# A change to a kernel

A Trainium2 kernel in Tile for eight cores. Each change is traced through the code before it is run; then its result is given, and at the end why.

## The inputs

From the reference program:

~~~python
kernel_name = 'mk_flamingo_gated_d1_seqx_r4_f37d0c'
~~~

The reference program's inputs, by name, type and shape, before any split over the cores:

~~~text
x: bfloat16 [32, 128, 256]
ctx_1024: bfloat16 [32, 128, 256]
g_xattn: bfloat16 [1]
g_ffn: bfloat16 [1]
L0_xattn_w_q: bfloat16 [256, 256]
L0_xattn_b_q: bfloat16 [256]
L0_xattn_w_k: bfloat16 [256, 256]
L0_xattn_b_k: bfloat16 [256]
L0_xattn_w_v: bfloat16 [256, 256]
L0_xattn_b_v: bfloat16 [256]
L0_xattn_w_o: bfloat16 [256, 256]
L0_xattn_b_o: bfloat16 [256]
L0_ffn_W1: bfloat16 [8, 256, 1024]
L0_ffn_b1: bfloat16 [8, 1024]
L0_ffn_W2: bfloat16 [8, 1024, 256]
L0_ffn_b2: bfloat16 [8, 256]
L0_ffn_Wr: bfloat16 [256, 8]
L0_ffn_br: bfloat16 [8]
~~~

## The kernel

This version passes the check below. Parts that the changes do not touch are left out, as marked.

~~~python
import concourse.bass as bass
import concourse.tile as tile
from concourse import mybir
from concourse.masks import make_identity
from concourse.libnrt import CoreAddress, get_dma_mask_from_physical, logical_to_physical_core_id
BF = mybir.dt.bfloat16
# ... lines 7 to 12 stand in the diff
NEG = -1.0e30
def input_shard_spec():
    s8 = ("core_a", "core_b", "hbm")
    return {"x": (s8, None, None), "ctx_1024": (s8, None, None)}
def gather_to_rank0(tc, cc, out, every, ob):
    nc = tc.nc
    out_v = out.rearrange("(r b) s d -> b s r d", b=4)
    for arm in tc.SwitchCoreId([mybir.EngineType.Pool, mybir.EngineType.SP]):
        r = arm.logical % 8
        first = arm.logical - r
        me = int(arm) % 128
        if r:
            to = logical_to_physical_core_id(first, arm.node_id_4)
            addr = CoreAddress.from_physical(to)
            mask = get_dma_mask_from_physical(me, to)
            for b in range(4):
                cc.remote_dma(every[:, b, r], ob[:, b], remote_sem=cc.sems[b], pid=addr.pnc,
                              routing_id=addr.rid, dma_engine_mask=mask)
        else:
            cc.wait_entry_barrier(synchronizes=[])
            inc = sum(bin(get_dma_mask_from_physical(logical_to_physical_core_id(first + p, arm.node_id_4), me)
                          ).count("1") for p in range(1, 8))
            nc.sync.dma_start(out=out_v[0, :, 0], in_=ob[:, 0])
            for b in range(4):
                cc.wait_inc(cc.sems[b], inc, acquire=[every[:, b]])
                if b:
                    nc.sync.dma_start(out=out_v[b, :, 0], in_=ob[:, b])
                nc.sync.dma_start(out=out_v[b, :, 1:8], in_=every[:, b, 1:8])
def kernel(tc, ins, outs):
    nc = tc.nc
    out = outs[0]
    with (
        tc.tile_pool(name="cst", bufs=1) as cst,
        tc.tile_pool(name="big", bufs=1) as big,
        tc.tile_pool(name="wk", bufs=2) as wk,
    ):
        fr_cm = tc.tile_pool(name="fr", bufs=1)
        fr = fr_cm.__enter__()
        ps_cm = tc.tile_pool(name="ps", bufs=1, space=bass.MemoryType.PSUM)
        ps = ps_cm.__enter__()
        ET = mybir.EngineType
        wn = {k: cst.tile([128, 2, 256], BF, name=f"w{k}n") for k in "qkvo"}
        def load_w(eng, k):
            eng.dma_start(out=wn[k][:], in_=ins[f"L0_xattn_w_{k}"].rearrange("(t p) d -> p t d", p=128))
        load_w(nc.scalar, "k")
        xt = fr.tile([128, 4, 256], BF, name="xt")
        nc.sync.dma_start(out=xt[:], in_=ins["x"].rearrange("b s d -> s b d"))
        g0 = cst.tile([128, 2], BF, name="g0")
        nc.gpsimd.dma_start(out=g0[:, 0:1], in_=ins["g_xattn"][:].unsqueeze(0).to_broadcast([128, 1]))
        nc.gpsimd.dma_start(out=g0[:, 1:2], in_=ins["g_ffn"][:].unsqueeze(0).to_broadcast([128, 1]))
        cx = fr.tile([128, 4, 256], BF, name="cx")
        nc.sync.dma_start(out=cx[:], in_=ins["ctx_1024"].rearrange("b s d -> s b d"))
        mh = cst.tile([128, 4], F32, name="mh")
        nc.vector.memset(mh[:], -0.5)
        warm = cst.tile([128, 4], F32, name="warm")
        nc.scalar.activation(warm[:], mh[:], AF.Tanh)
        load_w(nc.scalar, "q")
        load_w(nc.scalar, "v")
        bqk = cst.tile([4, 2, 4, 16], BF, name="bqk")
        for j, k in enumerate("qk"):
            nc.sync.dma_start(out=bqk[:, j], in_=ins[f"L0_xattn_b_{k}"].rearrange("(m i d) -> m i d", m=4, i=4))
        load_w(nc.sync, "o")
        bor = cst.tile([1, 256], BF, name="bor")
        nc.sync.dma_start(out=bor[:], in_=ins["L0_xattn_b_o"][:].unsqueeze(0))
        bvc = cst.tile([128, 2], BF, name="bvc")
        nc.sync.dma_start(out=bvc[:], in_=ins["L0_xattn_b_v"].rearrange("(t p) -> p t", p=128))
        boc = cst.tile([128, 2], BF, name="boc")
        nc.sync.dma_start(out=boc[:], in_=ins["L0_xattn_b_o"].rearrange("(t p) -> p t", p=128))
        brb = cst.tile([128, 8], BF, name="brb")
        nc.sync.dma_start(out=brb[:], in_=ins["L0_ffn_br"][:].unsqueeze(0).to_broadcast([128, 8]))
        wr = cst.tile([128, 2, 8], BF, name="wr")
        nc.sync.dma_start(out=wr[:], in_=ins["L0_ffn_Wr"].rearrange("(t p) e -> p t e", p=128))
        w1 = [big.tile([128, 2, 1024], BF, name=f"w1_{e}") for e in range(8)]
        w2 = [big.tile([128, 8, 256], BF, name=f"w2_{e}") for e in range(8)]
        b1n = cst.tile([64, 128], BF, name="b1n")
        b2n = cst.tile([8, 256], BF, name="b2n")
        for e in range(8):
            nc.sync.dma_start(out=w1[e][:], in_=ins["L0_ffn_W1"][e].rearrange("(t p) h -> p t h", p=128))
            nc.sync.dma_start(out=w2[e][:], in_=ins["L0_ffn_W2"][e].rearrange("(c p) d -> p c d", p=128))
# ... lines 92 to 99 stand in the diff
        wT = {}
        for k in "kq":
            wT[k] = cst.tile([128, 2, 16, 32], BF, name=f"w{k}T")
            nc.vector.memset(wT[k][:], 0.0)
        nc.vector.memset(bpad[:], 0.0)
        nc.vector.memset(bpad[:, 1, :, 16:17], 1.0)
        wT["v"] = cst.tile([128, 2, 256], BF, name="wvT")
        wT["o"] = cst.tile([128, 2, 256], BF, name="woT")
        NM = [fr.tile([128, 4, 4, 32], BF, name=f"NM{b}") for b in range(4)]
        nc.vector.memset(NM[0][:], 0.0)
        nc.vector.memset(NM[1][:], 0.0)
        ones = cst.tile([128, 128], BF, name="ones")
        crow = cst.tile([128, 256], BF, name="crow")
        row0 = cst.tile([128, 128], BF, name="row0")
        msk = big.tile([128, 5, 8], BF, name="msk")
        mk = cst.tile([128, 128], BF, name="mk")
        mk4 = mk[:].unsqueeze(1).to_broadcast([128, 4, 128])
# ... lines 117 to 131 stand in the diff
        QT = fr.tile([128, 4, 512], BF, name="QT")
        KT = fr.tile([128, 4, 512], BF, name="KT")
        qb = cst.tile([128, 2, 4], F32, name="qb")
        xn = fr.tile([128, 4, 256], BF, name="xn")
        x2 = big.tile([128, 4, 256], F32, name="x2")
        x2n = big.tile([128, 4, 256], BF, name="x2n")
        lg = big.tile([128, 4, 8], F32, name="lg")
        mx = big.tile([128, 4, 8], F32, name="mx")
        nws = cst.tile([128, 8], F32, name="nws")
        M = cst.tile([128, 2, 8], BF, name="M")
        wrg = cst.tile([128, 2, 8], BF, name="wrg")
        lgx = cst.tile([128, 4, 8], F32, name="lgx")
        pms = cst.tile([128, 5, 8], F32, name="pms")
        pws = cst.tile([128, 8], F32, name="pws")
        mv2 = cst.tile([128, 4, 2], F32, name="mv2")
        rs2 = cst.tile([128, 4], F32, name="rs2")
        nmr = cst.tile([128, 4], F32, name="nmr")
        mv1 = cst.tile([128, 4, 2], F32, name="mv1")
        rs1 = cst.tile([128, 4], F32, name="rs1")
        PTs = [fr.tile([128, 4, 4, 128], BF, name=f"PT{b}") for b in range(4)]
        def pool_constants():
            nc.gpsimd.memset(mk[:], 0.0)
            nc.gpsimd.affine_select(out=mk[:], in_=mk[:], compare_op=A.is_ge, fill=NEG, base=0,
                                    pattern=[[-1, 128]], channel_multiplier=1)
            for b in range(4):
                nc.gpsimd.memset(Va[b][:, :, 16:17], 1.0)
            nc.gpsimd.memset(ones[:], 1.0)
            nc.gpsimd.memset(crow[:], 0.0)
            nc.gpsimd.memset(row0[:], 0.0)
            nc.gpsimd.memset(row0[0:1], 1.0)
            nc.gpsimd.memset(mkT[:], 0.0)
            nc.gpsimd.affine_select(out=mkT[:], in_=mkT[:], compare_op=A.is_ge, fill=NEG, base=0,
                                    pattern=[[1, 128]], channel_multiplier=-1)
# ... lines 165 to 186 stand in the diff
            nc.vector.tensor_scalar(rs, var, 1e-5, None, A.add)
            nc.gpsimd.tensor_tensor(rs, rs, mh[:, 0:n], A.pow)
        def ln1_stats(h):
            st1 = wk.tile([128, 2, 6], F32, name="st1", tag="st1")
            j0 = 2 * h
            for j in range(2):
                nc.vector.bn_stats(st1[:, j], xt[:, j0 + j])
            for j in range(2):
                nc.vector.bn_aggr(mv1[:, j0 + j], st1[:, j])
            rstd(rs1[:, j0:j0 + 2], mv1[:, j0:j0 + 2, 1], 2)
        def ln1_apply(h):
            for j in (2 * h, 2 * h + 1):
                nc.vector.tensor_scalar(xn[:, j], xt[:, j], mv1[:, j, 0:1], rs1[:, j:j + 1], A.subtract, A.mult)
        def transpose_pair(src_ap, tag="mm"):
            pt = psum([128, 2, 2, 128], BF, "pt", tag)
            for dt in range(2):
                for j in range(2):
                    nc.tensor.transpose(pt[:, dt, j], src_ap[:, j, dt * 128:(dt + 1) * 128], ident[:])
            return pt
        def halves(dst, h):
            return dst[:, :, 256 * h:256 * h + 256].rearrange("p t (j c) -> p t j c", j=2)
        def heads_evict(k, pt):
            nc.scalar.copy(wT[k][:, :, :, 0:16], pt[:].rearrange("p t j (h d) -> p t (j h) d", d=16))
        def project(k, m, src, tag):
            p = psum([128, 512], F32, "p" + k, tag)
            for t in range(2):
                nc.tensor.matmul(p[:], wT[k][:, t, 4 * m:4 * m + 4], src[:, t], start=t == 0, stop=t == 1)
            return p
        sb, tb, pos_, pxs, st = {}, {}, {}, {}, {}
        def S(b, g):
            tok = slice(128 * b, 128 * b + 128)
            t_ = sb[b, g] = [psum([128, 4, 128], F32, "s", "s") for _ in range(2)]
            for ii in range(2):
                nc.tensor.matmul(t_[ii][:], ident[:], mk4, start=True, stop=False)
            for m in range(4):
                for ii in range(2):
                    r = slice(64 * g + 32 * ii, 64 * g + 32 * ii + 32)
                    nc.tensor.matmul(t_[ii][:, m], QT[r, m, tok], KT[r, m, tok], start=False, stop=m == 3)
        def R(b, i):
            nc.vector.tensor_reduce(NM[b][:, :, i, 16:17], sb[b, i // 2][i % 2][:], axis=AX.X, op=A.max,
                                    negate=True)
        def N(b):
            pn = sb[b, "n"] = psum([128, 4, 128], BF, "pn", "mm")
            for m in range(4):
                nc.tensor.transpose(pn[:, m], NM[b][:, m].rearrange("p i d -> p (i d)"), ident[:])
        def Q(b):
            q2 = sb[b, "q"] = wk.tile([128, 4, 128], BF, name="Q2")
            nc.vector.tensor_tensor(q2[:], sb[b, "n"][:], QT[:, :, 128 * b:128 * b + 128], A.add)
        def fill(n):
            for _ in range(n):
                pf = psum([128, 512], F32, "pf", "t")
                nc.tensor.matmul(pf[:], ident[:], mk4, start=True, stop=True)
        def T0(b, g, tag, warm=0):
            t_ = tb[b, g] = [psum([128, 4, 128], F32, "sT", tag) for _ in range(2)]
            for _ in range(warm):
                nc.tensor.matmul(t_[0][:], ident[:], mkT4, start=True, stop=True)
            for ii in range(2):
                nc.tensor.matmul(t_[ii][:], ident[:], mkT4, start=True, stop=False)
        def T(b, g, tag="t"):
            tok = slice(128 * b, 128 * b + 128)
            pre = (b, g) in tb
            t_ = tb[b, g] if pre else [psum([128, 4, 128], F32, "sT", tag) for _ in range(2)]
            tb[b, g] = t_
            for m in range(4):
                for ii in range(2):
                    r = slice(64 * g + 32 * ii, 64 * g + 32 * ii + 32)
                    nc.tensor.matmul(t_[ii][:, m], KT[r, m, tok], sb[b, "q"][r, m], start=not pre,
                                     stop=m == 3 if pre else True)
        def E(b, g):
            for ii in range(2):
                P = PTs[b][:, 2 * g + ii]
                nc.scalar.activation(P, tb[b, g][ii][:], AF.Exp)
                if (b, g) != (3, 1):
                    nc.gpsimd.affine_select(out=P, in_=P, compare_op=A.is_ge, fill=0.0, base=0,
                                            pattern=[[0, 4], [1, 128]], channel_multiplier=-1)
        def V(b):
            po = pos_[b] = psum([128, 16, 17], F32, "po", "mm")
            for i in range(4):
                for m in range(4):
                    nc.tensor.matmul(po[:, 4 * m + i], PTs[b][:, i, m], Va[b][:, 4 * m + i], start=True, stop=True)
        def O(b):
            po = pos_[b]
            ri = wk.tile([128, 16], F32, name="ri")
            nc.vector.reciprocal(ri[:], po[:, :, 16])
            o = st[b, "O"] = wk.tile([128, 16, 16], BF, name="O")
            nc.vector.tensor_tensor(o[:], po[:, :, 0:16], ri[:].unsqueeze(2).to_broadcast([128, 16, 16]), A.mult)
        def P(b, vec=False):
            o = st[b, "O"]
            pt = psum([128, 2, 128], BF, "ptO", "mm")
            for t in range(2):
                nc.tensor.transpose(pt[:, t], o[:, 8 * t:8 * t + 8].rearrange("p h d -> p (h d)"), ident[:])
            OT = st[b, "OT"] = wk.tile([128, 2, 128], BF, name="OT")
            if vec:
                nc.vector.tensor_copy(OT[:], pt[:])
            else:
                nc.scalar.copy(OT[:], pt[:])
        def X0(h):
            px = psum([128, 2, 256], F32, "px", "s")
            nc.tensor.matmul(px[:], ident[:], xt[:, 2 * h:2 * h + 2], start=True, stop=False)
            nc.tensor.matmul(px[:], row0[:], crow[:].unsqueeze(1).to_broadcast([128, 2, 256]), start=False,
                             stop=True)
            for j in range(2):
                st[2 * h + j, "px"] = px[:, j]
        def X(b):
            OT, px = st[b, "OT"], st[b, "px"]
            for t in range(2):
                nc.tensor.matmul(px, OT[:, t], wT["o"][:, t], start=False, stop=t == 1, skip_group_check=True)
            pl = st[b, "pl"] = psum([128, 8], F32, "pl", "mm")
            for t in range(2):
                nc.tensor.matmul(pl[:], OT[:, t], M[:, t], start=t == 0, stop=t == 1)
        def B(b):
            st2 = wk.tile([128, 6], F32, name="st2")
            nc.vector.bn_stats(st2[:], st[b, "px"])
            nc.vector.tensor_tensor(lgx[:, b], lgx[:, b], st[b, "pl"][:], A.add)
            nc.vector.bn_aggr(mv2[:, b], st2[:])
        def C(h):
            r = slice(2 * h, 2 * h + 2)
            rstd(rs2[:, r], mv2[:, r, 1], 2)
            for b in (2 * h, 2 * h + 1):
                nc.vector.scalar_tensor_tensor(lg[:, b], nws[:], mv2[:, b, 0:1], lgx[:, b], A.mult, A.add)
        def D(h):
            r = slice(2 * h, 2 * h + 2)
            two = (2 * h, 2 * h + 1)
            for b in two:
                nc.vector.scalar_tensor_tensor(lg[:, b], lg[:, b], rs2[:, b:b + 1], brb[:], A.mult, A.add)
            for b in two:
                nc.vector.max(mx[:, b], lg[:, b])
            nc.vector.scalar_tensor_tensor(nmr[:, r], mv2[:, r, 0], -1.0, rs2[:, r], A.mult, A.mult)
            nc.vector.tensor_tensor(msk[:, r], lg[:, r], mx[:, r, 1:2].to_broadcast([128, 2, 8]), A.is_ge)
# ... lines 316 to 322 stand in the diff
                pb_ = st["rc"] = psum([128, 512], F32, "prc", "mm")
                pm = pb_[:, 0:64].rearrange("p (a e) -> p a e", e=8)
                for t in range(2):
                    for c in range(2):
                        nc.tensor.matmul(pm[:, t], wn["o"][:, c, 128 * t:128 * t + 128], wr[:, c], start=c == 0,
                                         stop=c == 1)
                for c in range(2):
                    nc.tensor.matmul(pm[:, 2], ones[:], wr[:, c], start=c == 0, stop=c == 1)
                for b in range(4):
                    for c in range(2):
                        nc.tensor.matmul(pm[:, 3 + b], xnT[:, c, 128 * b:128 * b + 128], wr[:, c], start=c == 0,
                                         stop=c == 1)
                for t in range(2):
                    nc.tensor.matmul(pb_[0:1, 256:512], bvc[:, t:t + 1], wT["o"][:, t], start=t == 0, stop=t == 1)
                nc.scalar.mul(M[:], pm[:, 0:2], tg[:, 0:1])
                nc.scalar.copy(pms[:], pm[:, 2:7])
                return
            pb_ = st["rc"]
            pw_ = pb_[:, 64:72]
            for t in range(2):
                nc.tensor.matmul(pw_, bvc[:, t:t + 1].to_broadcast([128, 128]), M[:, t], start=t == 0, stop=False)
            for c in range(2):
                nc.tensor.matmul(pw_, boc[:, c:c + 1].to_broadcast([128, 128]), wrg[:, c], start=False,
                                 stop=c == 1)
        def router_constants3():
            pb_ = st["rc"]
            nc.vector.tensor_copy(pws[:], pb_[:, 64:72])
            nc.vector.scalar_tensor_tensor(crow[0:1], bor[:], tg[0:1, 0:1], pb_[0:1, 256:512], A.mult, A.add)
        def router_constants2():
            nc.vector.tensor_scalar(nws[:], pms[:, 0], -1.0, None, A.mult)
            sd1 = wk.tile([128, 4], F32, name="sd1")
            nc.vector.reciprocal(sd1[:], rs1[:])
            t1 = wk.tile([128, 4, 8], F32, name="t1")
            nc.vector.tensor_tensor(lgx[:], pms[:, 1:5], sd1[:].unsqueeze(2).to_broadcast([128, 4, 8]), A.mult)
            nc.vector.tensor_tensor(t1[:], nws[:].unsqueeze(1).to_broadcast([128, 4, 8]),
                                    mv1[:, :, 0:1].to_broadcast([128, 4, 8]), A.mult)
            nc.vector.tensor_tensor(t1[:], pws[:].unsqueeze(1).to_broadcast([128, 4, 8]), t1[:], A.subtract)
            nc.vector.tensor_tensor(lgx[:], lgx[:], t1[:], A.add)
        with tc.manual_schedule(engines={ET.PE, ET.Activation, ET.DVE}):
            for _ in range(6):
                pw0 = psum([128, 512], F32, "pw0", "t")
                nc.tensor.matmul(pw0[:], wT["k"][:, 0, 0:4], wT["k"][:, 0], start=True, stop=True)
            ln1_stats(0)
            ln1_stats(1)
            heads_evict("k", transpose_pair(wn["k"][:]))
            pool_constants()
            pc = [transpose_pair(cx[:, 2 * h:2 * h + 2]) for h in range(2)]
            nc.scalar.copy(halves(cxT[:], 0), pc[0][:])
            nc.vector.tensor_copy(halves(cxT[:], 1), pc[1][:])
            heads_evict("q", transpose_pair(wn["q"][:], "t"))
            nc.vector.tensor_copy(bpad[:, :, :, 0:16], bqk[:])
            pb0 = psum([128, 2, 4], BF, "pb0", "t")
            for j in range(2):
                nc.tensor.transpose(pb0[:, j], bpad[:, j].rearrange("p i d -> p (i d)"), ident[0:4, 0:4])
            ln1_apply(0)
            nc.vector.tensor_scalar(qb[:, 0], pb0[:, 0], 0.25, None, A.mult)
            nc.vector.tensor_copy(qb[:, 1], pb0[:, 1])
            ln1_apply(1)
            def k_evict(m, p, vec=False):
                if vec:
                    nc.vector.tensor_scalar(KT[:, m], p[:], qb[:, 1, m:m + 1], None, A.add)
                else:
                    nc.scalar.activation(KT[:, m], p[:], AF.Identity, bias=qb[:, 1, m:m + 1])
            def q_evict(m, p, vec):
                if vec:
                    nc.vector.tensor_scalar(QT[:, m], p[:], 0.25, qb[:, 0, m:m + 1], A.mult, A.add)
# ... lines 389 to 402 left out
            def VV(b, tag):
                pv = psum([128, 256], F32, "pv", tag)
# ... lines 405 to 407 left out
                nc.scalar.copy(Va[b][:, :, 0:16], pv[:].rearrange("p (h d) -> p h d", d=16))
            S(0, 0)
            S(0, 1)
            R(0, 0)
            R(0, 1)
            VV(0, "t")
            VV(1, "t")
            S(1, 0)
            R(0, 2)
            R(0, 3)
            nc.scalar.activation(tg[:], g0[:], AF.Tanh)
            N(0)
            pwo = transpose_pair(wn["o"][:])
            nc.scalar.mul(halves(wT["o"][:], 0), pwo[:], tg[:, 0:1])
            nc.scalar.mul(wrg[:], wr[:], tg[:, 0:1])
            S(1, 1)
            R(1, 0)
            Q(0)
            R(1, 1)
            T(0, 0)
            E(0, 0)
            router_constants(0)
            VV(2, "mm")
            S(2, 0)
            R(1, 2)
            R(1, 3)
            T(0, 1)
            E(0, 1)
            N(1)
            router_constants(1)
            S(2, 1)
            R(2, 0)
            Q(1)
            R(2, 1)
            VV(3, "mm")
            T(1, 0)
            E(1, 0)
            S(3, 0)
            R(2, 2)
            R(2, 3)
            router_constants3()
            T(1, 1)
            E(1, 1)
            N(2)
            S(3, 1)
            R(3, 0)
            Q(2)
            R(3, 1)
            V(0)
            T(2, 0)
            E(2, 0)
            T(2, 1, "s")
            E(2, 1)
            V(1)
            R(3, 2)
            O(0)
            R(3, 3)
            T0(3, 1, "s", 3)
            N(3)
            O(1)
            Q(3)
            T(3, 0)
            E(3, 0)
# ... lines 471 to 476 stand in the diff
            X(0)
            X0(1)
            X(1)
            B(0)
            V(2)
            O(2)
            B(1)
            fill(2)
            P(2)
            C(0)
            V(3)
            O(3)
            X(2)
            fill(2)
            P(3)
# ... lines 492 to 648 stand in the diff
~~~

## The check

Each version is built for the chip and then run in the instruction-level simulator with its race detector on. The run must end, and the outputs must be finite and agree with the reference within bounds. A version can fail by a data race, a semaphore race, a deadlock, NaN or inf, wrong values, a read of memory that it has not written, or a refusal by the build. The simulator fills memory that was never written with NaN and refuses most reads of bytes that still belong to an earlier tile. Tile gives a tile its slot at its first write; tiles of one tag take their slots in the order in which the code first writes them, while other ready work may be reordered; a deadlock over slots is found when the kernel is built.

## Change 1, to the kernel above

~~~diff
--- before.py
+++ after.py
@@ -7,6 +7,7 @@
 F32 = mybir.dt.float32
 F16 = mybir.dt.float16
 I32 = mybir.dt.int32
+U16 = mybir.dt.uint16
 A = mybir.AluOpType
 AF = mybir.ActivationFunctionType
 AX = mybir.AxisListType
@@ -92,8 +93,8 @@
             if e == 0:
                 nc.sync.dma_start(out=b1n[:], in_=ins["L0_ffn_b1"].rearrange("e (c p) -> (e c) p", p=128))
                 nc.sync.dma_start(out=b2n[:], in_=ins["L0_ffn_b2"][:])
-        kr = {ET.PE: {1: nc.tensor.to_reg(1)}, ET.Activation: {1: nc.scalar.to_reg(1)},
-              ET.DVE: {k: nc.vector.to_reg(k) for k in (1, 2, 512)}}
+        kr = {et: {k: eng.to_reg(k) for k in (1, 2)}
+              for eng, et in ((nc.tensor, ET.PE), (nc.scalar, ET.Activation), (nc.vector, ET.DVE))}
         ident = cst.tile([128, 128], BF, name="ident")
         make_identity(nc, ident[:])
         bpad = cst.tile([4, 2, 4, 32], BF, name="bpad")
@@ -117,15 +118,24 @@
         mkT = cst.tile([128, 128], BF, name="mkT")
         mkT4 = mkT[:].unsqueeze(1).to_broadcast([128, 4, 128])
         Va = [fr.tile([128, 16, 17], BF, name=f"Va{b}") for b in range(4)]
-        io0 = cst.tile([128, 512], F16, name="io0")
         io1 = cst.tile([128, 512], F16, name="io1")
         ut = cst.tile([128, 128], BF, name="ut")
-        pid_i = cst.tile([128, 1], F32, name="pid_i")
-        AUX = cst.tile([128, 4, 136], BF, name="AUX")
-        Ycat = big.tile([128, 2, 1536], BF, name="Ycat")
-        RB = big.tile([128, 1536], BF, name="RB")
-        xe_t = [big.tile([128, 3, 512], BF, name=f"xe{k}") for k in range(3)]
-        ye_t = [big.tile([128, 2, 512], BF, name=f"ye{k}") for k in range(2)]
+        io16 = cst.tile([128, 16], F16, name="io16")
+        io64 = cst.tile([128, 64], F16, name="io64")
+        tid = cst.tile([128, 4], F16, name="tid")
+        sel_lo = cst.tile([128, 16], F16, name="sel_lo")
+        rep = cst.tile([16, 128], F16, name="rep")
+        sel_hi = cst.tile([128, 8], F16, name="sel_hi")
+        def pairs(n, name):
+            t_ = big.tile([128, n], I32, name=name)
+            return t_, t_[:].bitcast(BF).rearrange("p (n t) -> p n t", t=2)
+        xT_, xT = pairs(1536, "xT")
+        XG_, XG = pairs(1536, "XG")
+        YC_, YC = pairs(3072, "YC")
+        ix1 = cst.tile([128, 65], U16, name="ix1")
+        ix2 = cst.tile([128, 2, 33], U16, name="ix2")
+        xe_t = [big.tile([128, 512, 2], BF, name=f"xe{k}") for k in range(3)]
+        ye_t = [big.tile([128, 512, 2], BF, name=f"ye{k}") for k in range(2)]
         tg = cst.tile([128, 2], F32, name="tg")
         cxT = fr.tile([128, 2, 512], BF, name="cxT")
         xnT = fr.tile([128, 2, 512], BF, name="xnT")
@@ -165,22 +175,22 @@
             nc.gpsimd.memset(NM[2][:], 0.0)
             nc.gpsimd.memset(NM[3][:], 0.0)
             nc.gpsimd.memset(msk[:, 4], 0.0)
-            nc.gpsimd.iota(io0[:], pattern=[[1, 512]], base=0, channel_multiplier=0,
+            nc.gpsimd.iota(io16[:], pattern=[[1, 16]], base=0, channel_multiplier=0,
+                           allow_small_or_imprecise_dtypes=True)
+            nc.gpsimd.iota(io64[:], pattern=[[1, 64]], base=0, channel_multiplier=0,
+                           allow_small_or_imprecise_dtypes=True)
+            nc.gpsimd.iota(tid[:], pattern=[[128, 4]], base=0, channel_multiplier=1,
                            allow_small_or_imprecise_dtypes=True)
             nc.gpsimd.iota(io1[:], pattern=[[1, 512]], base=1, channel_multiplier=0,
                            allow_small_or_imprecise_dtypes=True)
             nc.gpsimd.affine_select(out=ut[:], in_=ones[:], compare_op=A.is_gt, fill=0.0, base=0,
                                     pattern=[[1, 128]], channel_multiplier=-1)
-            nc.gpsimd.iota(pid_i[:], pattern=[[0, 1]], base=0, channel_multiplier=1,
-                           allow_small_or_imprecise_dtypes=True)
-            nc.gpsimd.memset(AUX[:], 0.0)
-            nc.gpsimd.tensor_copy(AUX[:, :, 32:40], pid_i[:].unsqueeze(1).to_broadcast([128, 4, 8]))
-            for j in range(4):
-                nc.gpsimd.memset(AUX[:, j, 64:72], float(j))
-            for t_ in xe_t:
-                nc.gpsimd.memset(t_[:, 2], 0.0)
+            for t_ in (xT_[:, 0:512], xT_[:, 1024:1536], XG_[:, 1026:1536], YC_[:, 0:1024], YC_[:, 2048:3072]):
+                nc.gpsimd.memset(t_, 0)
             for t_ in ye_t:
                 nc.gpsimd.memset(t_[:], 0.0)
+            nc.gpsimd.memset(ix1[:, 64:65], 0)
+            nc.gpsimd.memset(ix2[:, :, 32:33], 0)
         def psum(shape, dt, nm, tag):
             return ps.tile(shape, dt, name=nm, tag=tag, bufs={"s": 4, "t": 2, "mm": 2}[tag])
         def rstd(rs, var, n):
@@ -316,7 +326,13 @@
             for b in two:
                 nc.scalar.activation(x2n[:, b], st[b, "px"], AF.Identity, bias=nmr[:, b:b + 1],
                                      scale=rs2[:, b:b + 1])
-            for b in two:
+        def TX(b):
+            pt = psum([128, 2, 128], BF, "ptX", "mm")
+            for t in range(2):
+                nc.tensor.transpose(pt[:, t], x2n[:, b, 128 * t:128 * t + 128], ident[:])
+            nc.scalar.copy(xT[:, 512 + 128 * b:640 + 128 * b].rearrange("p c t -> p t c"), pt[:])
+        def X2(h):
+            for b in (2 * h, 2 * h + 1):
                 nc.scalar.copy(x2[:, b], st[b, "px"])
         def router_constants(part):
             if part == 0:
@@ -471,6 +487,11 @@
             T(3, 1)
             E(3, 1)
             router_constants2()
+            nc.vector.tensor_copy(rep[:].rearrange("l (h m) -> l h m", m=16),
+                                  ident[0:16, 0:16].unsqueeze(1).to_broadcast([16, 8, 16]))
+            with nc.allow_low_precision("0/1 rows"):
+                nc.vector.tensor_reduce(sel_lo[:], ident[:].rearrange("p (h l) -> p l h", l=16), axis=AX.X, op=A.add)
+                nc.vector.tensor_reduce(sel_hi[:], ident[:].rearrange("p (h l) -> p h l", l=16), axis=AX.X, op=A.add)
             P(0, True)
             P(1, True)
             X0(0)
@@ -492,157 +513,200 @@
             D(0)
             B(2)
             X(3)
-            fill(6)
             B(3)
+            TX(0)
+            TX(1)
+            X2(0)
+            pp = psum([128, 5, 8], F32, "pp", "mm")
+            nc.tensor.matmul(pp[:], ones[:], msk[:, 4:5].to_broadcast([128, 5, 8]), start=True, stop=False)
+            def count(i):
+                nc.tensor.matmul(pp[:, i + 1:5], ones[:], msk[:, i:i + 1].to_broadcast([128, 4 - i, 8]),
+                                 start=False, stop=False, skip_group_check=True)
+            count(0)
+            count(1)
+            pb1 = psum([128, 80], BF, "pb1", "mm")
+            nc.tensor.transpose(pb1[:, 0:64], b1n[:], ident[0:64, 0:64])
+            for t in range(2):
+                nc.tensor.transpose(pb1[:, 64 + 8 * t:72 + 8 * t], b2n[:, 128 * t:128 * t + 128], ident[0:8, 0:8])
+            b1T = cst.tile([128, 80], F32, name="b1T")
+            nc.scalar.copy(b1T[:], pb1[:])
             C(1)
+            fill(4)
             D(1)
-        pp = ps.tile([128, 5, 8], F32, name="pp", tag="t", bufs=2)
-        nc.tensor.matmul(pp[:], ones[:], msk[:, 4:5].to_broadcast([128, 5, 8]), start=True, stop=False)
-        for i in range(4):
-            nc.tensor.matmul(pp[:, i + 1:5], ones[:], msk[:, i:i + 1].to_broadcast([128, 4 - i, 8]),
-                             start=False, stop=False, skip_group_check=True)
-        nc.tensor.matmul(pp[:], ut[:], msk[:], start=False, stop=True)
-        ci = big.tile([1, 2, 8], I32, name="ci")
-        nc.vector.tensor_scalar(ci[:, 0], pp[0:1, 4], 1.0, None, A.max)
-        pos1 = big.tile([128, 4, 8], F32, name="pos1")
-        nc.vector.scalar_tensor_tensor(pos1[:], pp[:, 0:4], 1.0, msk[:, 0:4], A.add, A.mult)
-        G0 = wk.tile([128, 4, 512], BF, name="G", tag="G", bufs=2)
-        for j in range(4):
-            nc.vector.tensor_scalar(G0[:, j], io1[:], pos1[:, j, 0:1], None, A.is_equal)
-        cb = big.tile([1, 2, 8], F32, name="cb")
-        nc.vector.tensor_copy(cb[:, 0], pp[0:1, 4])
-        cum = big.tile([1, 8], F32, name="cum")
-        nc.vector.tensor_tensor_scan(cum[:], ones[0:1, 0:8], cb[:, 0], 0.0, A.mult, A.add)
-        nc.vector.tensor_tensor(cb[:, 1], cum[:], cb[:, 0], A.subtract)
-        nc.vector.tensor_scalar(ci[:, 1], cb[:, 1], 1024.0, None, A.min)
-        why = "counts and bases come from 0/1 masks over 512 tokens"
-        _, cnts = nc.values_load_multi_w_load_instructions(
-            ci[:, 0], engines=[ET.PE, ET.Activation, ET.DVE], min_val=1, max_val=512,
-            skip_runtime_bounds_check_because=why)
-        _, bases = nc.values_load_multi_w_load_instructions(
-            ci[:, 1], engines=[ET.DVE], min_val=0, max_val=1024, skip_runtime_bounds_check_because=why)
-        ew = big.tile([128, 4, 8], F32, name="ew")
-        nc.vector.tensor_tensor(ew[:], lg[:], mx[:, :, 0:1].to_broadcast([128, 4, 8]), A.subtract)
-        nc.scalar.activation(ew[:], ew[:], AF.Exp)
-        nc.vector.tensor_tensor(ew[:], ew[:], msk[:, 0:4], A.mult)
-        sm = big.tile([128, 4], F32, name="sm")
-        nc.vector.tensor_reduce(sm[:], ew[:], axis=AX.X, op=A.add)
-        nc.vector.reciprocal(sm[:], sm[:])
-        nc.vector.tensor_scalar(sm[:], sm[:], tg[:, 1:2], None, A.mult)
-        nc.vector.tensor_tensor(AUX[:, :, 0:8], ew[:], sm[:].unsqueeze(2).to_broadcast([128, 4, 8]), A.mult)
-        pb1 = ps.tile([128, 64], BF, name="pb1", tag="mm", bufs=2)
-        nc.tensor.transpose(pb1[:], b1n[:], ident[0:64, 0:64])
-        b1T = cst.tile([128, 64], F32, name="b1T")
-        nc.scalar.copy(b1T[:], pb1[:])
+            count(2)
+            count(3)
+            nc.tensor.matmul(pp[:], ut[:], msk[:], start=False, stop=True)
+            ew = big.tile([128, 4, 8], F32, name="ew")
+            nc.vector.tensor_tensor(ew[:], lg[:], mx[:, :, 0:1].to_broadcast([128, 4, 8]), A.subtract)
+            nc.scalar.activation(ew[:], ew[:], AF.Exp)
+            TX(2)
+            TX(3)
+            X2(1)
+            ci = big.tile([1, 2, 8], I32, name="ci")
+            nc.vector.tensor_scalar(ci[:, 0], pp[0:1, 4], 1.0, None, A.max)
+            pos1 = big.tile([128, 4, 8], F32, name="pos1")
+            nc.vector.scalar_tensor_tensor(pos1[:], pp[:, 0:4], 1.0, msk[:, 0:4], A.add, A.mult)
+            G0 = wk.tile([128, 4, 512], BF, name="G", tag="G", bufs=2)
+            for j in range(4):
+                nc.vector.tensor_scalar(G0[:, j], io1[:], pos1[:, j, 0:1], None, A.is_equal)
+            cum = big.tile([128, 8], F32, name="cum")
+            nc.vector.tensor_tensor_scan(cum[:], ones[:, 0:8], pp[:, 4], 0.0, A.mult, A.add)
+            base = big.tile([128, 8], F32, name="base")
+            nc.vector.tensor_tensor(base[:], cum[:], pp[:, 4], A.subtract)
+            nc.vector.tensor_scalar(ci[:, 1], base[0:1], 1024.0, None, A.min)
+            why = "counts and bases come from 0/1 masks over 512 tokens"
+            _, cnts = nc.values_load_multi_w_load_instructions(
+                ci[:, 0], engines=[ET.PE, ET.Activation, ET.DVE], min_val=1, max_val=512,
+                skip_runtime_bounds_check_because=why)
+            _, bases = nc.values_load_multi_w_load_instructions(
+                ci[:, 1], engines=[ET.DVE], min_val=0, max_val=1024, skip_runtime_bounds_check_because=why)
+            abs1 = big.tile([128, 4, 8], F32, name="abs1")
+            top = big.tile([128, 4, 8], F32, name="top")
+            sl = big.tile([128, 3, 8], I32, name="sl")
+            oh_lo = big.tile([128, 8, 16], F16, name="oh_lo")
+            oh_hi = big.tile([128, 8, 64], F16, name="oh_hi")
+            sh = big.tile([128, 8, 8], F16, name="sh")
+            def token_slots():
+                bm = wk.tile([128, 4, 8], F32, name="bm")
+                nc.vector.tensor_tensor(bm[:], msk[:, 0:4], base[:].unsqueeze(1).to_broadcast([128, 4, 8]), A.mult)
+                nc.vector.tensor_tensor(abs1[:], pos1[:], bm[:], A.add)
+                for j in range(4):
+                    nc.vector.max(top[:, j], abs1[:, j])
+            def slot_digits():
+                nc.vector.tensor_scalar(sl[:, 0].rearrange("p (j a) -> p j a", a=2), top[:, :, 0:2], 1.0, None,
+                                        A.subtract)
+                nc.vector.tensor_scalar(sl[:, 1], sl[:, 0], 15, None, A.bitwise_and)
+                nc.vector.tensor_scalar(sl[:, 2], sl[:, 0], 4, None, A.arith_shift_right)
+                nc.vector.tensor_tensor(oh_lo[:], sl[:, 1].unsqueeze(2).to_broadcast([128, 8, 16]),
+                                        io16[:].unsqueeze(1).to_broadcast([128, 8, 16]), A.is_equal)
+                nc.vector.tensor_tensor(oh_hi[:], sl[:, 2].unsqueeze(2).to_broadcast([128, 8, 64]),
+                                        io64[:].unsqueeze(1).to_broadcast([128, 8, 64]), A.is_equal)
+                lo4 = oh_lo[:].rearrange("p (j a) l -> p j (a l)", a=2)
+                nc.vector.tensor_tensor(lo4, lo4, tid[:].unsqueeze(2).to_broadcast([128, 4, 32]), A.mult)
         ps_cm.__exit__(None, None, None)
         fr_cm.__exit__(None, None, None)
         bk_cm = tc.tile_pool(name="bk", bufs=1, reuse_waits="tile")
         bk = bk_cm.__enter__()
         ps2_cm = tc.tile_pool(name="ps2", bufs=1, space=bass.MemoryType.PSUM, reuse_waits="tile")
         ps = ps2_cm.__enter__()
-        shp = {}
+        shp, hTs, pys, phs = {}, {}, {}, {}
+        wgt = big.tile([128, 4, 2], F32, name="wgt")
         def set_shapes(e):
-            pr, ar, vr = nc.tensor.shape_register(e), nc.scalar.shape_register(e), nc.vector.shape_register(e)
-            v2 = nc.vector.shape_register(8 + e)
-            one = (kr[ET.DVE][1], kr[ET.DVE][1])
-            n1, s5 = (kr[ET.DVE][1], cnts[e]), kr[ET.DVE][512]
-            nc.vector.move_shape([vr, v2], [[n1, one, one, one], [n1, (s5, kr[ET.DVE][2]), one, one]])
-            for eng, reg, et in ((nc.tensor, pr, ET.PE), (nc.scalar, ar, ET.Activation)):
-                k1 = kr[et][1]
-                eng.move_shape([reg], [[(k1, cnts[e]), (k1, k1), (k1, k1), (k1, k1)]])
-            shp[e] = (pr, ar, vr, v2)
-        hTs = {}
-        def gather(e):
-            set_shapes(e)
-            pr, ar, vr, v2 = shp[e]
+            shp[e] = {}
+            for eng, et in ((nc.tensor, ET.PE), (nc.scalar, ET.Activation), (nc.vector, ET.DVE)):
+                n, k1, k2 = cnts[e], kr[et][1], kr[et][2]
+                one = (k1, k1)
+                regs = shp[e][et] = [eng.shape_register(2 * e), eng.shape_register(2 * e + 1)]
+                eng.move_shape(regs, [[(k1, n), one, one, one], [(k2, n), one, one, one]])
+        def onehot(e):
+            vr = shp[e][ET.DVE][0]
             G = wk.tile([128, 4, 512], BF, name="G", tag="G", bufs=2) if e else G0
             for j in range(4 if e else 0):
                 nc.vector.tensor_scalar(G[:, j].shape_from_register(vr), io1[:].shape_from_register(vr),
                                         pos1[:, j, e:e + 1], None, A.is_equal)
-            pg = ps.tile([128, 3, 512], F32, name="pg", tag="pg", bufs=1)
-            for k in range(3):
-                for j in range(4):
-                    lhs = x2n[:, j, 128 * k:128 * k + 128] if k < 2 else AUX[:, j, e:e + 128]
-                    nc.tensor.matmul(pg[:, k].shape_from_register(pr), lhs, G[:, j].shape_from_register(pr),
-                                     start=j == 0, stop=j == 3)
-            xe = xe_t[e % 3]
-            nc.vector.tensor_copy(xe[:, 0:2].shape_from_register(v2), pg[:, 0:2].shape_from_register(v2))
-            nc.vector.tensor_copy(xe[:, 2].shape_from_register(vr), pg[:, 2].shape_from_register(vr))
-            nc.vector.tensor_copy(RB[:, bass.ds(bases[e], 512)], xe[:, 2])
-        pys = {}
+            return G
+        def gather(e, G):
+            pr, (vr, v2) = shp[e][ET.PE][0], shp[e][ET.DVE]
+            pg = ps.tile([128, 2, 512], F32, name="pg", tag="py", bufs=2)
+            for j in range(4):
+                for k in range(2):
+                    nc.tensor.matmul(pg[:, k].shape_from_register(pr), x2n[:, j, 128 * k:128 * k + 128],
+                                     G[:, j].shape_from_register(pr), start=j == 0, stop=j == 3)
+            for k in range(2):
+                nc.vector.tensor_copy(xe_t[e % 3][:, :, k].shape_from_register(v2), pg[:, k].shape_from_register(vr))
+        def take(e):
+            nc.vector.tensor_copy(xe_t[e % 3][:], XG[:, bass.ds(bases[e], 512)])
         def ffn1_chunk(e, c):
-            pr, ar, vr, v2 = shp[e]
-            xe = xe_t[e % 3]
+            (pr, pr2), ar = shp[e][ET.PE], shp[e][ET.Activation][0]
             if c == 0:
                 hTs[e] = wk.tile([128, 8, 512], BF, name="hT", tag="hT", bufs=2)
-            ph = ps.tile([128, 512], F32, name="ph", tag="ph", bufs=3)
+            ph = ps.tile([128, 512], F32, name="ph", tag="ph", bufs=4)
             for t in range(2):
                 nc.tensor.matmul(ph[:].shape_from_register(pr), w1[e][:, t, 128 * c:128 * c + 128],
-                                 xe[:, t].shape_from_register(pr), start=t == 0, stop=t == 1)
+                                 xe_t[e % 3][:, :, t].shape_from_register(pr2), start=t == 0, stop=t == 1)
             nc.scalar.activation(hTs[e][:, c].shape_from_register(ar), ph[:].shape_from_register(ar),
                                  AF.Gelu, bias=b1T[:, 8 * e + c:8 * e + c + 1])
         def ffn2_chunk(e, c):
-            pr, ar, vr, v2 = shp[e]
+            pr, (vr, v2) = shp[e][ET.PE][0], shp[e][ET.DVE]
             if c == 0:
-                pys[e] = ps.tile([128, 2, 512], F32, name="py", tag="py", bufs=1)
+                pys[e] = ps.tile([128, 2, 512], F32, name="py", tag="py", bufs=2)
             for t in range(2):
                 nc.tensor.matmul(pys[e][:, t].shape_from_register(pr), w2[e][:, c, 128 * t:128 * t + 128],
                                  hTs[e][:, c].shape_from_register(pr), start=c == 0, stop=c == 7)
             if c == 7:
                 ye = ye_t[e % 2]
-                nc.vector.tensor_copy(ye[:].shape_from_register(v2), pys[e][:].shape_from_register(v2))
-                nc.vector.tensor_copy(Ycat[:, :, bass.ds(bases[e], 512)], ye[:])
-        def slot_tables():
-            pr_ = ps.tile([128, 8, 128], BF, name="pr_", tag="pg", bufs=1)
-            for k in range(8):
-                nc.tensor.transpose(pr_[:, k], RB[:, 128 * k:128 * k + 128], ident[:])
-            nc.vector.tensor_copy(sc[:], pr_[:].rearrange("p k (a c) -> p k a c", c=32)[:, :, 0:3, 0])
-            nc.vector.scalar_tensor_tensor(tid[:], sc[:, :, 2], 128.0, sc[:, :, 1], A.mult, A.add)
-            for k in range(8):
-                nc.vector.tensor_scalar(GT[:, k], io0[:], tid[:, k:k + 1], None, A.is_equal)
-        def b2_term(b):
-            pw = ps.tile([8, 128], BF, name="pw", tag="ph", bufs=3)
-            nc.tensor.transpose(pw[:], AUX[:, b, 0:8], ident[:])
-            wT8 = wk.tile([8, 128], BF, name="wT8")
-            nc.vector.tensor_copy(wT8[:], pw[:])
-            pb = ps.tile([128, 256], F32, name="pb", tag="ph", bufs=3)
-            nc.tensor.matmul(pb[:], wT8[:], b2n[:], start=True, stop=True)
-            nc.vector.tensor_tensor(x2[:, b], pb[:], x2[:, b], A.add)
-        sc = big.tile([128, 8, 3], F32, name="sc")
-        tid = big.tile([128, 8], F32, name="tid")
-        GT = bk.tile([128, 8, 512], BF, name="GT")
-        gather(0)
-        gather(1)
-        for c in range(8):
-            ffn1_chunk(0, c)
-        for e in range(8):
-            if e + 2 < 8:
-                gather(e + 2)
-            if e == 6:
-                slot_tables()
-            for c in range(8):
-                if e + 1 < 8:
-                    ffn1_chunk(e + 1, c)
-                if 2 <= e < 6 and c == 4:
-                    b2_term(e - 2)
-                ffn2_chunk(e, c)
-        Yn = bk.tile([128, 8, 256], BF, name="Yn")
-        for k in range(8):
-            pt = ps.tile([128, 256], BF, name="ptY", tag="ph", bufs=3)
-            for t in range(2):
-                nc.tensor.transpose(pt[:, 128 * t:128 * t + 128], Ycat[:, t, 128 * k:128 * k + 128], ident[:])
-            if k % 2:
-                nc.scalar.mul(Yn[:, k], pt[:], sc[:, k, 0:1])
-            else:
-                nc.vector.tensor_scalar(Yn[:, k], pt[:], sc[:, k, 0:1], None, A.mult)
+                for t in range(2):
+                    nc.vector.tensor_scalar(ye[:, :, t].shape_from_register(v2), pys[e][:, t].shape_from_register(vr),
+                                            b1T[:, 64 + 8 * t + e:65 + 8 * t + e], None, A.add)
+                nc.vector.tensor_copy(YC[:, bass.ds(1024 + bases[e], 512)], ye[:])
+        def index_lists():
+            pi = ps.tile([16, 2, 64], F32, name="pi", tag="ph", bufs=4)
+            for q in range(8):
+                nc.tensor.matmul(pi[:, 0], oh_lo[:, q], oh_hi[:, q], start=q == 0, stop=q == 7)
+            nc.tensor.matmul(pi[:, 1], sel_lo[:], sh[:], start=True, stop=True)
+            ii = wk.tile([16, 2, 64], F16, name="ii")
+            nc.vector.tensor_copy(ii[:], pi[:])
+            pi = ps.tile([128, 2, 64], F32, name="pi2", tag="ph", bufs=4)
+            nc.tensor.matmul(pi[:], rep[:], ii[:], start=True, stop=True)
+            nc.vector.tensor_copy(ix1[:, 0:64], pi[:, 0])
+            nc.vector.tensor_copy(ix2[:, :, 0:32], pi[:, 1].rearrange("p (h c) -> p h c", c=32))
+            for a, b in ((0, 528), (528, 1026)):
+                nc.gpsimd.indirect_copy(XG_[:, a:b], xT_[:, 512:1024], ix1[:, a // 16:(b + 15) // 16], True)
+        def slot_rows():
+            nc.vector.tensor_tensor(sh[:], sel_hi[:].unsqueeze(1).to_broadcast([128, 8, 8]),
+                                    sl[:, 0].unsqueeze(2).to_broadcast([128, 8, 8]), A.mult)
+        def gate_weights():
+            nc.vector.tensor_tensor(ew[:], ew[:], msk[:, 0:4], A.mult)
+            sm = wk.tile([128, 4], F32, name="sm")
+            nc.vector.tensor_reduce(sm[:], ew[:], axis=AX.X, op=A.add)
+            nc.vector.reciprocal(sm[:], sm[:])
+            nc.vector.tensor_scalar(sm[:], sm[:], tg[:, 1:2], None, A.mult)
+            nc.vector.tensor_tensor(ew[:], ew[:], sm[:].unsqueeze(2).to_broadcast([128, 4, 8]), A.mult)
+            for a in range(2):
+                eq = wk.tile([128, 4, 8], F32, name="eq")
+                nc.vector.tensor_tensor(eq[:], abs1[:], top[:, :, a:a + 1].to_broadcast([128, 4, 8]), A.is_equal)
+                nc.vector.tensor_tensor(eq[:], eq[:], ew[:], A.mult)
+                nc.vector.tensor_reduce(wgt[:, :, a], eq[:], axis=AX.X, op=A.add)
+        with tc.manual_schedule(engines={ET.PE, ET.Activation, ET.DVE}):
+            set_shapes(0)
+            set_shapes(1)
+            gather(0, G0)
+            token_slots()
+            G1 = onehot(1)
+            for c in range(4):
+                ffn1_chunk(0, c)
+            slot_digits()
+            slot_rows()
+            gather(1, G1)
+            for c in range(4, 8):
+                ffn1_chunk(0, c)
+            index_lists()
+            for e in range(2, 8):
+                set_shapes(e)
+            for e in range(8):
+                for c in range(8):
+                    if e + 1 < 8:
+                        ffn1_chunk(e + 1, c)
+                    ffn2_chunk(e, c)
+                    if c == 3 and e + 2 < 8:
+                        take(e + 2)
+                if e == 0:
+                    gate_weights()
         ob = bk.tile([128, 4, 256], BF, name="ob")
         every = bk.tile([128, 4, 8, 256], BF, name="every")
         with tc.collective(replica_groups=[list(range(8))], shared_outs=[every[:]], sems=4) as cc:
             for b in range(4):
-                pc = ps.tile([128, 256], F32, name="pc", tag="ph", bufs=3)
-                for k in range(8):
-                    nc.tensor.matmul(pc[:], GT[:, k, 128 * b:128 * b + 128], Yn[:, k], start=k == 0, stop=k == 7)
-                nc.vector.tensor_tensor(ob[:, b], pc[:], x2[:, b], A.add)
+                if b % 2 == 0:
+                    yg_ = bk.tile([128, 516], I32, name=f"yg{b}")
+                    nc.gpsimd.indirect_copy(yg_[:], YC_[:, 1024:2048], ix2[:, b // 2], True)
+                    yg = yg_[:].bitcast(BF).rearrange("p (n t) -> p n t", t=2)
+                pt = ps.tile([128, 2, 256], BF, name="ptY", tag="ph", bufs=4)
+                for a in range(2):
+                    for t in range(2):
+                        nc.tensor.transpose(pt[:, a, 128 * t:128 * t + 128], yg[:, 256 * (b % 2) + 128 * a:256 * (b % 2) + 128 * a + 128, t], ident[:])
+                acc = wk.tile([128, 256], F32, name="acc")
+                nc.vector.scalar_tensor_tensor(acc[:], pt[:, 0], wgt[:, b, 0:1], x2[:, b], A.mult, A.add)
+                nc.vector.scalar_tensor_tensor(ob[:, b], pt[:, 1], wgt[:, b, 1:2], acc[:], A.mult, A.add)
             gather_to_rank0(tc, cc, out, every, ob)
         ps2_cm.__exit__(None, None, None)
         bk_cm.__exit__(None, None, None)
~~~

### Trace

1. Hunks in order.
   - U16 is added. `kr` holds 1 and 2 on PE, ACT and DVE.
   - Tiles AUX, RB, Ycat, io0 and pid_i go. xT, XG, YC (int32 words seen as bf16 pairs), ix1, ix2, selectors and two-wide xe/ye come.
   - `pool_constants` changes its iotas and memsets.
   - D loses the x2 copies, now `X2`. `TX` (tag "mm") fills xT.
   - rep, sel_lo and sel_hi are built on DVE.
   - Router counts move into the first manual schedule: pp and pb1 on "mm".
   - The second phase has tags py (2 bufs) and ph (4 bufs), shape registers 2e and 2e+1, `take`, `index_lists`, `gate_weights` and a second manual schedule.
   - The tail gathers YC by ix2 and combines with wgt.

2. Do the "mm" slots lock up? First writes run ..., ptO(3), pl(3), ptX0, ptX1, pp, pb1, ptX2, ptX3 over two slots. If ptX2 takes pp's slot, PE waits for `ci`, `pos1`, `cum` and `base` on DVE. Those need the `ut` matmul, earlier on PE, earlier DVE work and Pool's constants. No edge returns from those reads to TX(2); no cycle.

3. Does pp lose a partial sum? Its only start=True is over all 40 columns. `count(0..3)` and `ut` follow with start=False. pb1 and the fills have other banks, so no `first_mm` of theirs touches pp's bits. count(0) and count(1) read msk 0 and 1 from D(0); counts 2 and 3 come after D(1). msk[:,4] is the Pool zero. Hence pp[:,4] is the total on every partition, as `cum` over 128 partitions needs. `cum` and `base` each take one PSUM tensor, inside VectorE's limit.

4. pb1 transposes: columns 0-63, 64-71 and 72-79, starts on 4-byte boundaries and even lengths, the safe form for 2-byte transposes in the Trainium skill's PSUM page. Column 64+8t+e holds b2[e, 128t+p], the scalar used in `ffn2_chunk`. b2 is thus added before the gate weight, replacing `b2_term`.

5. PSUM in phase two: pg/py [128,2,512] fp32 is 2 banks × 2 bufs = 4; ph is 1 × 4 = 4. Eight, exactly full. The py order is pg0, pg1, py0, py1; DVE empties pg0 before py0 needs it. In `gather` the two k groups lie in separate banks, so interleaved starts are harmless.

6. Shape registers run 0 to 15, the former maximum. Entry one is (1, n), entry two (2, n). `xe[:, :, k]` with v2 writes n elements at step 2, and `ffn1_chunk` reads the same n with pr2. xe_t has lost its memset: is unwritten data read? xe0 and xe1 are written for n and read for n; xe2 onward comes from `take`, all 512 pairs. Covered.

7. Slot arithmetic. abs1 = pos1 + base·msk is 1-based and zero where unmasked; `top[:, :, 0:2]` − 1 is a token's two slots. Example slot 37: lo 5, hi 2. oh_lo·tid against oh_hi puts the token at (5, 2) of pi[:,0]. fp16 is exact to 2048; tokens reach 511, slots 1023. pi[:,1] starts after pi[:,0] ends; the second start clears bits, not data.

8. Replication: rep[l, 16h+m] = ident[l, m], so partition p gets row p%16. The list order is index i at partition i%16, column i//16. The Trainium skill does not give `indirect_copy`'s layout; the code is self-consistent with a wrap over each core's 16 partitions. ix1 has 65 columns: [0,528) uses 33, [528,1026) uses columns 33-64, 498 of 512 indices. Column 64 is the memset 0.

9. Are all XG words written? 512 tokens by two choices fill slots 0-1023, `indirect_copy` writes 0-1025, memset 1026-1535. `take` at base up to 1024 ends at 1536. Written throughout.

10. YC: slots lie at 1024+base. With counts at most 512, each 512-wide write reaches the next base, and the tail is overwritten by later experts on in-order DVE. The greatest end is 2560 of 3072. ye is memset first, so stale tails are finite. Is 0-1023 covered? The last expert reaches at least 1024. Closed.

11. Output list: sel_lo^T·sh gives column q·8+h, row l, so position q·128+p, q = 2j+a. Half b//2 has 32 columns plus a zero column: 33 ≥ 516/16. The tail reads 256·(b%2)+128·a, matching b = 2·half + b%2. For b=3: half 1, offset 256, tokens 384-511. `wgt[:, b, a]` uses the same `top` order. Word t of a pair is feature 128t+p, matching TX and ye.

12. Second manual order. DVE: gather0 copies, token_slots, onehot(1), digits, rows, gather1 copies, index copies. PE: gather0, ffn1(0) chunks 0-3, gather1, chunks 4-7, pi, then the loop. At e=0, c=3, take(2) waits for Pool, which waits for ix1, already earlier on DVE. At e=1 take(3) rewrites xe0, whose ffn1(0) readers are past. At e=5 take(7) writes xe1; ffn1(6) reads xe0. No cycle; Tile tracks the buffers.

13. Operand legality. Pool touches SBUF only. Integer and/shift act on int32 sl. sel_lo's fp16 reduce lies under `allow_low_precision`. Matmuls pair fp16 with fp16. X2 later: px sits on "s", where no new tile is asked for afterwards. SBUF: about 34 KiB for the new stores against about 31 KiB of old ones; small growth. Lines 389-402 and 405-407 are left out.

14. No fault was followed to failure. The riskiest new access is `indirect_copy` through the int32 tiles XG_ and YC_, whose counts and wrap depend on the builder; the line closing its coverage is `(XG_[:, 1026:1536]`'s memset with the 0-1026 gathers. The forecast is that it will pass, with residual risk in a builder refusal of that instruction or an index mistake.

Verdict before the run: it passes the check (chance of passing: 73 in 100).

### Result

The version passed the check.

## Why change 1 passed

A near version read memory that it had not written, or went out of bounds:

~~~text
concourse.bass_interp.WorkerFailure: Worker process crashed during simulation: 1 (exit code 1), 2 (exit code 1), 3 (exit code 1), 4 (exit code 1), 5 (exit code 1), 6 (exit code 1), 7 (exit code 1), 8 (exit code 1)
Worker 1 raised RuntimeError: Attempt to read data for sbuf tensor x2_244 (id: 84) accessed memory that's uninitialized
(The other workers' errors are in this exception's `raised`, and on stderr.)
~~~

From that version to this one (the hunks that bear on the fault; 3 others are left out):

~~~diff
--- before.py
+++ after.py
@@ -538,4 +542,5 @@
             TX(2)
             TX(3)
+            X2(1)
             ci = big.tile([1, 2, 8], I32, name="ci")
             nc.vector.tensor_scalar(ci[:, 0], pp[0:1, 4], 1.0, None, A.max)
@@ -693,10 +697,12 @@
         with tc.collective(replica_groups=[list(range(8))], shared_outs=[every[:]], sems=4) as cc:
             for b in range(4):
-                yg = bk.tile([128, 258, 2], BF, name=f"yg{b}")
-                nc.gpsimd.indirect_copy(yg[:], YC[:], ix2[:, b], True)
+                if b % 2 == 0:
+                    yg_ = bk.tile([128, 516], I32, name=f"yg{b}")
+                    nc.gpsimd.indirect_copy(yg_[:], YC_[:, 1024:2048], ix2[:, b // 2], True)
+                    yg = yg_[:].bitcast(BF).rearrange("p (n t) -> p n t", t=2)
                 pt = ps.tile([128, 2, 256], BF, name="ptY", tag="ph", bufs=4)
                 for a in range(2):
                     for t in range(2):
-                        nc.tensor.transpose(pt[:, a, 128 * t:128 * t + 128], yg[:, 128 * a:128 * a + 128, t], ident[:])
+                        nc.tensor.transpose(pt[:, a, 128 * t:128 * t + 128], yg[:, 256 * (b % 2) + 128 * a:256 * (b % 2) + 128 * a + 128, t], ident[:])
                 acc = wk.tile([128, 256], F32, name="acc")
                 nc.vector.scalar_tensor_tensor(acc[:], pt[:, 0], wgt[:, b, 0:1], x2[:, b], A.mult, A.add)
~~~

The easiest break is coverage of `x2`. The change takes the residual copies out of `D(h)` and puts them in `X2(h)`, which writes only `x2[:, 2 * h]` and `x2[:, 2 * h + 1]`. Each half therefore needs its own call, and this version has both: `X2(0)` stands after `TX(1)`, and `X2(1)` after `TX(3)`. The tail reads all four blocks in `nc.vector.scalar_tensor_tensor(acc[:], pt[:, 0], wgt[:, b, 0:1], x2[:, b], A.mult, A.add)`. The old `b2_term`, which also touched `x2`, is gone.

The near version lacks the one line `X2(1)`, so `x2[:, 2]` and `x2[:, 3]` have no writer. Its message, "sbuf tensor x2_244 (id: 84) accessed memory that's uninitialized", names the tile but not the instruction. The read is likely the `acc` one at b=2, since no other printed line reads `x2`. In the earlier kernel the copies inside `D(0)` and `D(1)` covered both halves.

The deciding rule, that a version can fail by a read of memory that it has not written, comes from the check and the message. The other printed edits between the two versions concern index offsets, views and call sizes, and the message does not point to them; three more hunks are not printed.

On a chip. No chip run of this version is shown, and a pass in the simulator leaves that open.

The trace in hindsight. The outcome was right, but no step closed the decisive risk: step 1 noted "D loses the x2 copies, now `X2`" and step 13 checked only the "s" slot, never that both halves are called.

Step 13 undercounts in "about 31 KiB of old ones". AUX 1,088, Ycat 6,144, RB 3,072, xe 9,216, ye 4,096, io0 1,024, GT 8,192 and Yn 4,096 make 36,928 bytes, about 36 KiB. The new 34,816 also leaves out the two `yg_` tiles, 4,128 bytes, which makes 38,944, so "small growth" still holds for these stores.

Step 8 rested on a guess at the layout of `indirect_copy`; the pass settles that wrap and the int32 views for the simulator only.

To carry over. When a change moves a helper's writes out of a function that ran once per half into a new helper, list each call of the new one and check that its slices together cover every slice read later.
